# A change to a kernel

A Trainium2 kernel in raw Bass. Each change is traced through the code before it is run; then its result is given, and at the end why.

## The inputs

From the reference program:

~~~python
kernel_name = 'mk_gnn_ffn_d1_gnn_r8_481e9d'
~~~

The reference program's inputs, by name, type and shape:

~~~text
x: float32 [12500, 256]
src: int32 [200000]
dst: int32 [200000]
edge_weight: float32 [200000]
L0_gnn_W1: float32 [256, 256]
L0_gnn_b1: float32 [256]
L0_gnn_W2: float32 [256, 256]
L0_gnn_b2: float32 [256]
L0_ffn_W1: float32 [256, 1024]
L0_ffn_b1: float32 [1024]
L0_ffn_Wg: float32 [1024, 8]
L0_ffn_bg: float32 [8]
L0_ffn_Wd: float32 [8, 1024, 256]
L0_ffn_bd: float32 [8, 256]
~~~

## The kernel

This version passes the check below. Parts that the changes do not touch are left out, as marked.

~~~python
import concourse.bass as bass
from concourse import mybir
from contextlib import ExitStack
P = 128
def bass_gnn_then_routed_ffn(
    nc: bass.Bass,
    x: bass.AP,
    src: bass.AP,
    dst: bass.AP,
    edge_weight: bass.AP,
    gnn_W1: bass.AP,
    gnn_b1: bass.AP,
# ... lines 13 to 16 left out
    ffn_Wg: bass.AP,
    ffn_bg: bass.AP,
    ffn_Wd: bass.AP,
# ... lines 20 to 26 stand in the diff
    HID = ffn_W1.shape[1]
    NX = ffn_Wg.shape[1]
    KC = C // P
    KH = HID // P
    T = 4
    GE = T * P
    W = 96
    SLOTS = 8
    HALF = SLOTS // 2
    ITERS = -(-E // (GE * SLOTS))
    NG = ITERS * SLOTS
    NH = NG // HALF
    NB = -(-N // P)
    LAST = N - (NB - 1) * P
    NPAD = NB * P
    LEAD = 2
    DEPTH = 5
    AGG = NPAD + W
    GCH = -(-NG // P)
    TBL = NG + 8
    FULL_ROWS = E // GE
    LAST_EDGES = E - FULL_ROWS * GE
    BODY = (GCH - 1) * P
    TAILG = NG - BODY
    NT = NB + NX - 1
    QB = 4
    RING = 2 * QB
    LB = 7
    PAY = HID + C
    FAR = float(NT * P)
    PG = P + NX
    PERB = 512 // PG
    FUSED = 2 * PERB
# ... lines 60 to 76 stand in the diff
            return ctx.enter_context(nc.sbuf_tensor(name, shape, dt))
        def ps(name, shape):
            return ctx.enter_context(nc.psum_tensor(name, shape, f32))
        def sem(name):
            return ctx.enter_context(nc.semaphore(name))
        aggT = sb("aggT", [P, KC, AGG])
# ... lines 83 to 89 stand in the diff
        cur = sb("cur", [P, T])
        woff = sb("woff", [P, KWIN + 1])
        regs = sb("regs", [1, NH, 4], i32)
        wins = sb("wins", [1, NG, 2], i32)
        wg1 = sb("wg1", [P, KC, C])
        wg2 = sb("wg2", [P, KC, C])
        w1 = sb("w1", [P, KC, HID])
        identg = sb("identg", [P, KH, PG])
        b1col = sb("b1col", [P, KH])
        brow = sb("brow", [P, 2 * C + NX])
        zb = sb("zb", [P, C])
        ident = sb("ident", [P, P])
# ... lines 102 to 108 stand in the diff
        rstd = sb("rstd", [P, LNB, T])
        nmr = sb("nmr", [P, LNB, T])
        zeros = sb("zeros", [P, KC, P])
# ... lines 112 to 115 left out
        HT = work[:, 0:HID].rearrange("p (k n) -> p k n", k=KH)
        hid = work[:, HID:2 * HID].rearrange("p (k n) -> p k n", k=KH)
        payh = work[:, 2 * HID:3 * HID]
        w0 = 3 * HID
        xnT = work[:, w0:w0 + C].rearrange("p (k n) -> p k n", k=KC)
        xn2, x1, xb = (work[:, w0 + C * n:w0 + C * (n + 1)] for n in (1, 2, 3))
        hout = payh[:, 0:C]
        bstat = sb("bstat", [P, 6])
        bmv = sb("bmv", [P, 2])
        bstd = sb("bstd", [P, 2])
        lgpart = sb("lgpart", [P, 2, NX])
# ... lines 127 to 138 stand in the diff
            v = flat[:, n * RW:(n + 1) * RW]
            return (v if dt is f32 else v.bitcast(dt)).rearrange("p (c e) -> p c e", c=GCH)
        rdst_i, rsrc_i, rwgt, rdst, rsrc, rrel = table(0, i32), table(1, i32), table(2), table(3), table(4), table(5)
        def gvec(n, dt=f32):
            v = flat[:, 6 * RW + n * GCH:6 * RW + (n + 1) * GCH]
            return v if dt is f32 else v.bitcast(dt)
        def grow(n, dt=f32):
            v = work[0:1, n * GCH * P:(n + 1) * GCH * P]
# ... lines 147 to 157 left out
        payx = flat[:, o2 + QB * C:o2 + QB * C + QB * PAY].rearrange("p (b f) -> p b f", b=QB)
# ... lines 159 to 166 left out
        pA = ps("pA", [P, 2, 512])
# ... lines 168 to 171 left out
        pOV = pZ[:, C:C + KC * W]
        pROW = (pC[0:1, 0:NG], pC[0:1, 512:512 + NG], pT[0:1, 0:NG])
        pL = pT[:, 0:2 * NT]
        pF = pC[:, :].rearrange("p (b n) -> p b n", b=2)[:, :, 0:PERB * PG].rearrange("p b (c g) -> p b c g", g=PG)
        pLG = pA[:, 1, KC * W:KC * W + NX]
        block = ctx.enter_context(nc.Block())
# ... lines 178 to 184 stand in the diff
        s_tchain = sem("dve_table_step")
        s_float = sem("edge_rows_float")
        s_tT = sem("table_transposed")
# ... lines 188 to 192 left out
        s_xin = [sem(f"x_loaded_{i}") for i in range(SLOTS)]
        s_xst = [sem(f"xn_stored_{i}") for i in range(SLOTS)]
# ... lines 195 to 199 left out
        s_na = sem("normalised_by_act")
        s_np = sem("normalised_by_pool")
        s_aggclear = sem("aggT_cleared")
# ... lines 203 to 208 stand in the diff
        s_ovS = [sem(f"overflow_S_ready_{l}") for l in range(2)]
        s_ovmm = [sem(f"overflow_multiplied_{l}") for l in range(2)]
        s_ovadd = [sem(f"overflow_added_{l}") for l in range(2)]
        s_ovc = [sem(f"overflow_window_moved_{l}") for l in range(2)]
        s_stage = [sem(f"block_staged_{l}") for l in range(2)]
        s_z = [sem(f"Z_ready_{l}") for l in range(2)]
        s_zexp = [sem(f"Z_exp_ready_{l}") for l in range(2)]
# ... lines 216 to 222 stand in the diff
        s_xb = sem("x_block_loaded")
        s_tick = sem("dve_tick_step")
# ... lines 225 to 233 left out
        s_lgp = sem("logits_parts_ready")
        s_lg = sem("logits_copied")
# ... lines 236 to 242 stand in the diff
        s_oh = sem("choice_ready")
        s_rank = sem("ranks_ready")
# ... lines 245 to 260 left out
        def need(eng, semaphore, value):
            if isinstance(value, int) and value < 1:
                return
            eng.wait_ge(semaphore, value)
        def hold(eng, semaphore, value):
            if isinstance(value, int) and value < 1:
                return
            eng.wait_ge(semaphore, value)
            if not isinstance(value, int):
                eng.sem_inc(s_held[eng.engine], 1)
        class Steps:
            def __init__(self, eng, semaphore):
                self.eng, self.sem, self.base, self.n = eng, semaphore, 0, 0
            def then(self, ins, own=False):
                self.n += 1
                ins.then_inc(self.sem, 1)
                (hold if own else need)(self.eng, self.sem, self.base + self.n)
# ... lines 278 to 285 left out
        def block_of(j):
            return bass.ds(j * -P + (NB - 1) * P, P)
        def flows(k, j):
            return not isinstance(j, int) or j - k < NB
        def half_flags(eng, h):
            v = eng.value_load(regs[0:1, bass.ds(h, 1), 0], min_val=0, max_val=(1 << 17) - 1)
            return v >> 16, (v >> 8) & 255, v & 255
        def overflow_windows(eng, g):
            ws = eng.value_load(wins[0:1, bass.ds(g, 1), 0], min_val=0, max_val=NG * P)
            we = eng.value_load(wins[0:1, bass.ds(g, 1), 1], min_val=0, max_val=NG * P)
            return ws, we
        def ticks(eng, start, end, tick):
            with eng.If(start < end):
# ... lines 299 to 304 stand in the diff
                return x[bass.ds(c * (T * P), T * P), :].rearrange("(t p) f -> p t f", p=P)
            def xn_chunk(c):
                return xn_d[bass.ds(c * (T * P), T * P), :].rearrange("(t p) f -> p t f", p=P)
            AHEAD = SLOTS - 2
            for c in range(2):
                sp.dma_start(rows[:, c, :, :], x_chunk(c)).then_inc(s_xin[c], 16)
            sp.wait_ge(s_rows_clear, 3)
            for to, frm in ((rdst_i, dst), (rsrc_i, src), (rwgt, edge_weight)):
                sp.dma_start(to[:, 0:GCH - 1, :],
                             frm[0:BODY * GE].rearrange("(c p e) -> p c e", p=P, e=GE)).then_inc(s_rows, 16)
                sp.dma_start(to[0:FULL_ROWS - BODY, GCH - 1, :],
                             frm[BODY * GE:FULL_ROWS * GE].rearrange("(p e) -> p e", e=GE)).then_inc(s_rows, 16)
                sp.dma_start(to[FULL_ROWS - BODY:FULL_ROWS - BODY + 1, GCH - 1, 0:LAST_EDGES],
                             frm[FULL_ROWS * GE:E].rearrange("(a e) -> a e", a=1)).then_inc(s_rows, 16)
            for c in range(2, AHEAD):
                sp.dma_start(rows[:, c, :, :], x_chunk(c)).then_inc(s_xin[c], 16)
            for i in runs(sp, LNI):
                for s in range(SLOTS):
                    c = SLOTS * i + s
                    to = (s + AHEAD) % SLOTS
                    if not isinstance(i, int) or c + AHEAD <= LNC:
                        need(sp, s_xst[to], 16 * (i + 1 if s >= 2 else i))
                        if isinstance(i, int) and c + AHEAD == LNC:
                            sp.dma_start(rows[:, to, 0, :], x[LNC * T * P:(NB - 1) * P, :]).then_inc(s_xin[to], 16)
                            sp.dma_start(rows[0:LAST, to, 1, :], x[(NB - 1) * P:N, :]).then_inc(s_xin[to], 16)
                        else:
                            sp.dma_start(rows[:, to, :, :], x_chunk(c + AHEAD)).then_inc(s_xin[to], 16)
# ... lines 332 to 334 left out
                    sp.dma_start(xn_chunk(c), rows[:, s, :, :]).then_inc(s_xst[s], 16)
            sp.wait_ge(s_nd, LNC + 1)
            sp.wait_ge(s_na, LNC + 1)
            sp.dma_start(xn_d[LNC * T * P:(NB - 1) * P, :], rows[:, 0, 0, :]).then_inc(s_xst[0], 16)
            sp.dma_start(xn_d[(NB - 1) * P:N, :], rows[0:LAST, 0, 1, :]).then_inc(s_xst[0], 16)
            for to, frm in ((wg1, gnn_W1), (wg2, gnn_W2), (w1, ffn_W1),
                            (identg[:, :, P:PG], ffn_Wg)):
                sp.dma_start(to[:, :, :], frm.rearrange("(k p) n -> p k n", p=P)).then_inc(s_w, 16)
            for at, frm in ((0, gnn_b1), (C, gnn_b2), (2 * C, ffn_bg)):
                n = frm.shape[0]
                sp.dma_start(brow[:, at:at + n], frm.rearrange("(a n) -> a n", a=1).to_broadcast([P, n]))\
# ... lines 346 to 388 stand in the diff
                             ffn_Wd[:, k * P:(k + 1) * P, :].rearrange("x p c -> p x c")).then_inc(s_wd, 16)
            sp.dma_start(bd, ffn_bd.rearrange("x (a c) -> a (x c)", a=1).to_broadcast([P, NX * C])).then_inc(s_wd, 16)
            sp.wait_ge(s_out[0], 16 * (NT // QB + 1))
            for q in range(1, QB):
                sp.wait_ge(s_out[q], 16 * (NT // QB))
        @block.gpsimd
        def _(pool):
            pool.memset(rdst_i[0:TAILG, GCH - 1, :], N - 1).then_inc(s_rows_clear, 1)
            pool.memset(rsrc_i[0:TAILG, GCH - 1, :], 0).then_inc(s_rows_clear, 1)
            pool.memset(rwgt[0:TAILG, GCH - 1, :], 0.0).then_inc(s_rows_clear, 1)
            pool.memset(ones[:, :], 1.0).then_inc(s_const, 1)
            pool.wait_ge(s_const, 1)
            pool.affine_select(out=ident[:, :], in_=ones[:, :], compare_op=ALU.is_equal, fill=0.0, base=0,
                               pattern=[[-1, P]], channel_multiplier=1).then_inc(s_const, 1)
            pool.affine_select(out=flip[:, :], in_=ones[:, :], compare_op=ALU.is_equal, fill=0.0, base=-(P - 1),
                               pattern=[[1, P]], channel_multiplier=1).then_inc(s_const, 1)
            pool.affine_select(out=before[:, :], in_=ones[:, :], compare_op=ALU.is_gt, fill=0.0, base=0,
# ... lines 406 to 414 stand in the diff
            for i in runs(pool, LNI):
                for s in range(SLOTS):
                    c = SLOTS * i + s
                    hold(pool, s_nmr, c + 1)
# ... lines 419 to 437 stand in the diff
                                .then_inc(s_gath[layer][s], 16)
            for i in runs(pool, NB // (2 * LB)):
                for n in range(2):
                    c = 2 * i + n
                    hold(pool, s_lmm, c - 1)
                    hold(pool, s_in, c + 1)
# ... lines 444 to 454 stand in the diff
                pool.indirect_dma_start(out, bass.IndirectOffsetOnAxis(ids[:, r:r + 1], 0), obuf[:, q, :],
                                        None, bounds_check=N - 1, oob_is_err=False).then_inc(s_out[q], 16)
            for q in range(QB):
                gather(q, q, q)
            for i in runs(pool, NT // RING):
# ... lines 460 to 466 left out
        def _(act):
            def copy_table(n):
# ... lines 469 to 471 left out
                at = NG - c * P - cnt
# ... lines 473 to 475 left out
            def root(c, par, n):
                act.wait_ge(s_var, c + 1)
                act.activation(std[:, par, 0:n], mv[:, par, 0:n, 1], ACT.Sqrt, bias=epsc[:, :]).then_inc(s_std, 1)
            def normalise(c, slot, par, n):
                act.wait_ge(s_nmr, c + 1)
                for t in range(1, max(n - 1, 2)):
                    last = act.activation(rows[:, slot, t, :], rows[:, slot, t, :], ACT.Identity,
                                          bias=nmr[:, par, t:t + 1], scale=rstd[:, par, t:t + 1])
                last.then_inc(s_na, 1)
            for i in runs(act, LNI):
# ... lines 486 to 491 stand in the diff
                        normalise(c - 1, (s - 1) % SLOTS, (s - 1) % LNB, T)
            root(LNC, 0, LTAIL)
            normalise(LNC - 1, SLOTS - 1, LNB - 1, T)
            normalise(LNC, 0, 0, LTAIL)
            act.wait_ge(s_tcopied, 3 * GCH)
            act.wait_ge(s_const, NCONST)
            act.wait_ge(s_grow, 1)
            act.activation(aggT[:, 1, :], zeros[:, 0, 0:1].to_broadcast([P, AGG]), ACT.Copy).then_inc(s_aggclear, 1)
# ... lines 500 to 505 left out
            def exponent(layer, j):
                act.wait_ge(s_zb[layer], j + 2)
                act.wait_ge(s_elu[layer], j + 1)
# ... lines 509 to 511 left out
            def tick1(j, h):
                if flows(0, j):
                    stage_block(0, j, h)
                exponent(0, j)
# ... lines 516 to 521 stand in the diff
                if flows(1, j):
                    exponent(1, j)
                if flows(2, j):
                    act.wait_ge(s_var2, j + 1)
# ... lines 526 to 532 stand in the diff
                if flows(4, j):
# ... lines 534 to 547 stand in the diff
                tick2(j, None)
            act.wait_ge(s_dlog, 1)
# ... lines 550 to 561 left out
        def _(dve):
# ... lines 563 to 565 left out
            dve.wait_ge(s_const, 3)
            v.tensor_copy(identg[:, :, 0:P], ident[:, :].unsqueeze(1).to_broadcast([P, KH, P])).then_inc(s_const, 1)
            def tables():
                dve.wait_ge(s_rows, 9 * 16)
                parts = ((P, slice(0, GCH - 1)), (TAILG, slice(GCH - 1, GCH)))
                for n, c in parts:
                    v.tensor_copy(rsrc[0:n, c, :], rsrc_i[0:n, c, :]).then_inc(s_float, 1)
                    tc.then(v.tensor_copy(rdst[0:n, c, :], rdst_i[0:n, c, :]))
                LO, HI, D, Q = gvec(0), gvec(1), gvec(2), gvec(3)
                Di, Qi, NVi = gvec(5, i32), gvec(6, i32), gvec(7, i32)
                tc.then(v.memset(flat[:, 6 * RW:6 * RW + 2 * GCH], 0.0))
# ... lines 577 to 582 stand in the diff
                     .then_inc(s_float, 1)
                assert W == 96
# ... lines 585 to 593 left out
            def statistics(c, slot, par, n):
                for t in range(n):
                    last = v.bn_stats(stats[:, par, t, :], rows[:, slot, t, :])
                lnc.then(last, own=True)
                for t in range(n):
                    last = v.bn_aggr(mv[:, par, t, :], stats[:, par, t, :])
                last.then_inc(s_var, 1)
            def scales(c, slot, par, n):
                dve.wait_ge(s_std, c + 1)
                lnc.then(v.reciprocal(rstd[:, par, 0:n], std[:, par, 0:n]))
                v.scalar_tensor_tensor(out=nmr[:, par, 0:n], in0=mv[:, par, 0:n, 0], scalar=-1.0,
                                       in1=rstd[:, par, 0:n], op0=ALU.mult, op1=ALU.mult).then_inc(s_nmr, 1)
# ... lines 606 to 621 left out
            dve.wait_ge(s_xin[0], 16 * (LNI + 2))
            dve.wait_ge(s_na, LNC - (LNB - 1))
            dve.wait_ge(s_np, LNC - (LNB - 1))
            statistics(LNC, 0, 0, LTAIL)
            scales(LNC - 1, SLOTS - 1, LNB - 1, T)
            scales(LNC, 0, 0, LTAIL)
            def stage_idx(layer, h, half):
                v.tensor_copy(idx[:, half, :, :], tsrc[:, :, bass.ds(h * HALF, HALF)].rearrange("p t g -> p g t"))\
                 .then_inc(s_idx[layer], 1)
            dve.wait_ge(s_tcopied, 3 * GCH)
# ... lines 632 to 637 stand in the diff
            tc.then(v.tensor_copy(LOr[:, 0:NG], pROW[0]))
            tc.then(v.tensor_copy(HIr[:, 0:NG], pROW[1]))
            tc.then(v.tensor_copy(NVf[:, 0:NG], pROW[2]))
            tc.then(v.tensor_tensor_scan(INC[:, 0:NG], NVf[:, 0:NG], NVf[:, 0:NG], 0.0, ALU.add, ALU.bypass))
            tc.then(v.tensor_tensor(STA[:, 0:NG], INC[:, 0:NG], NVf[:, 0:NG], ALU.subtract))
            for r, frm in ((0, STA), (1, INC)):
                tc.then(v.tensor_copy(wins[0:1, :, r], frm[:, 0:NG]))
            LO4 = LOr[:, 0:NG].rearrange("o (h g) -> o h g", g=HALF)
# ... lines 646 to 675 left out
            for sm in (s_zb[0], s_zb[1], s_xn2, s_hb, s_elu[0], s_elu[1], s_var2, s_xTc, s_lg):
                dve.sem_inc(sm, 1)
            dve.sem_inc(s_o, 2)
            dve.wait_ge(s_const, NCONST)
            dve.wait_ge(s_tcopied, 3 * GCH)
# ... lines 681 to 683 left out
            def build_S(layer, g, half):
                dve.wait_ge(s_mm[layer], g + (SLOTS - 1))
                for t in range(T):
                    last = v.tensor_scalar(S[:, half, t, :], iota_w[:, :], tdst[:, t, bass.ds(g, 1)],
                                           twgt[:, t, bass.ds(g, 1)], ALU.is_equal, ALU.mult)
                last.then_inc(s_S[layer], 1)
            def overflow(layer, g, base):
                ws, we = overflow_windows(dve, g)
                with dve.If(ws < we):
                    with dve.Fori(ws, we) as w:
                        k = within(w - ws + 1, 1, KWIN)
                        v.tensor_scalar(cur[:, :], tdst[:, :, bass.ds(g, 1)].rearrange("p t g -> p (t g)"),
                                        woff[:, bass.ds(k, 1)], None, ALU.subtract).then_inc(s_ovc[layer], 1)
                        dve.wait_ge(s_ovc[layer], w + 1)
                        for t in range(T):
                            last = v.tensor_scalar(Sov[:, t, :], iota_w[:, :], cur[:, t:t + 1],
                                                   twgt[:, t, bass.ds(g, 1)], ALU.is_equal, ALU.mult)
                        last.then_inc(s_ovS[layer], 1)
                        dve.wait_ge(s_ovmm[layer], w + 1)
                        at = within(base + k * W, 0, N - 1)
# ... lines 704 to 707 left out
            def edges_half(layer, h, with_overflow):
                for u in range(HALF):
                    g = HALF * h + u
                    if u % 2 == 0:
                        pair = dve.value_load(regs[0:1, bass.ds(h, 1), 1 + u // 2], min_val=0,
                                              max_val=(1 << 2 * PACK) - 1)
                        bases = [nc.s_assert_within(one, 0, N - 1, skip_runtime_bounds_check_because=
                                                    "a dst is below the number of nodes")
                                 for one in (pair & ((1 << PACK) - 1), pair >> PACK)]
                    hold(dve, s_add[layer], g + 2)
                    if with_overflow:
                        overflow(layer, g, bases[u % 2])
                    dve.wait_ge(s_mm[layer], g + 1 + SLOTS)
                    to = aggT[:, :, bass.ds(bases[u % 2], W)]
                    v.tensor_tensor(to, to, pA[:, u % 2, 0:KC * W].rearrange("p (k n) -> p k n", k=KC), ALU.add)\
                     .then_inc(s_add[layer], 1)
                    build_S(layer, g + 2, u % 2)
            def z_biased(layer, j):
                dve.wait_ge(s_z[layer], j + 1)
                dve.wait_ge(s_zexp[layer], j + 1)
                dve.wait_ge(s_elu[layer], j + 1)
                v.tensor_tensor(zb[:, :], pZ[:, 0:C], brow[:, layer * C:(layer + 1) * C], ALU.add)\
                 .then_inc(s_zb[layer], 1)
            def elu(layer, j, to):
# ... lines 732 to 738 stand in the diff
            def tick1(j):
                z_biased(0, j)
                elu(0, j, hout).then_inc(s_elu[0], 1)
                if flows(0, j):
                    dve.wait_ge(s_blkclear, j + 1)
            bc = Steps(dve, s_tick)
            def tick2(j):
                bc.base, bc.n = 3 * j, 0
# ... lines 747 to 757 left out
                if flows(1, j):
                    bc.then(elu(1, j, zb[:, :]))
                if flows(2, j):
                    dve.wait_ge(s_std2, j + 2)
                    bc.then(v.reciprocal(bstd[:, 1:2], bstd[:, 0:1]))
                    dve.wait_ge(s_xT, j + 1)
# ... lines 764 to 770 stand in the diff
                    bc.then(v.bn_stats(bstat[:, :], x1), own=True)
                    v.bn_aggr(bmv[:, :], bstat[:, :]).then_inc(s_var2, 1)
                dve.wait_ge(s_payc, j + 2)
                hold(dve, s_log, j + 2)
# ... lines 775 to 778 left out
                v.tensor_tensor(LG[:, bass.ds(j * -1 + (NB - 1 + DEPTH), 1), :].rearrange("p b e -> p (b e)"), lgpart[:, 0, :],
                                lgpart[:, 1, :], ALU.add).then_inc(s_lg, 1)
            for layer in range(2):
                if layer:
# ... lines 783 to 789 stand in the diff
                for half in range(2):
                    build_S(layer, half, half)
                with dve.Fori(0, ITERS) as i:
                    for half in range(2):
                        h = 2 * i + half
                        ovf, start, end = half_flags(dve, h)
                        with dve.If(ovf > 0):
                            edges_half(layer, h, True)
# ... lines 798 to 806 left out
            dve.wait_ge(s_lg, NB + DEPTH + 1)
            dve.wait_ge(s_mm[1], NG + SLOTS)
            lg = LG[:, 0:NB, :]
            DL, EX, SC, OH, CNT, INC, PL = (gate(n) for n in range(7))
# ... lines 811 to 831 left out
            HB = NB // 2
# ... lines 833 to 835 left out
            for e in range(NX):
                last = v.tensor_tensor_scan(INC[:, :, e], CNT[:, :, e], CNT[:, :, e], 0.0, ALU.add, ALU.bypass)
            gc.then(last)
            gc.then(v.tensor_tensor(PL, INC, CNT, ALU.subtract))
            n_e, tiles, ends, starts, first = (zexp[:, 8 * n:8 * n + NX] for n in range(5))
# ... lines 841 to 850 left out
            for n in range(2):
                half = PL[:, n * HB:(n + 1) * HB, :]
# ... lines 853 to 898 left out
            def output(t, q):
                ec = dve.value_load(etab[0:1, bass.ds(t, 1)], min_val=0, max_val=(NX - 1) * C)
                dve.wait_ge(s_y, t + 3)
                v.tensor_tensor(obuf[:, q, :], pA[:, q % 2, 0:C], bd[:, bass.ds(ec, C)], ALU.add).then_inc(s_yb, 1)
                dve.wait_ge(s_yb, t + 1)
                v.scalar_tensor_tensor(out=obuf[:, q, :], in0=obuf[:, q, :], scalar=lists[:, 1, bass.ds(t, 1)],
                                       in1=payx[:, q, HID:PAY], op0=ALU.mult, op1=ALU.add).then_inc(s_o, 1)
# ... lines 906 to 914 left out
            dve.wait_ge(s_out[0], 16 * (NT // QB))
            output(NT - 1, 0)
        @block.tensor
        def _(pe):
            mm = nc.tensor.matmul
            for layer in range(2):
                pe.sem_inc(s_mm[layer], SLOTS)
            pe.wait_ge(s_const, 3)
            pe.wait_ge(s_gvec, 1)
            for c in range(GCH):
                cnt = P if c < GCH - 1 else TAILG
                at = NG - c * P - cnt
                for to, vector in zip(pROW, (gvec(0), gvec(1), gvec(3))):
                    last = mm(to[:, at:at + cnt], vector[0:cnt, c:c + 1], flip[0:cnt, P - cnt:P],
                              start=True, stop=True)
            last.then_inc(s_grow, 1)
            pe.wait_ge(s_float, 2 + GCH)
            pe.wait_ge(s_rows, 9 * 16)
            n = 0
            for rowtable in (rrel, rsrc, rwgt):
                for c in range(GCH):
                    cnt = P if c < GCH - 1 else TAILG
                    need(pe, s_tcopied, n - 1)
                    for t in range(T):
                        at = (n % 2) * 512 + t * P
                        last = mm(pB[:, at:at + cnt], rowtable[0:cnt, c, t * P:(t + 1) * P],
                                  flip[0:cnt, P - cnt:P], start=True, stop=True)
                    last.then_inc(s_tT, 1)
                    n += 1
            pe.wait_ge(s_tcopied, 3 * GCH)
            pe.wait_ge(s_regs, 1)
            pe.wait_ge(s_const, NCONST)
# ... lines 947 to 956 stand in the diff
                wg = (wg1, wg2)[layer]
                pe.wait_ge(s_stage[layer], j + 2)
                pe.wait_ge(s_zb[layer], j + 2)
                for k in range(KC):
                    last = mm(pZ[:, 0:C], stage[:, k, :], wg[:, k, :], start=(k == 0), stop=(k == KC - 1))
                last.then_inc(s_z[layer], 1)
            def tick1(j):
                z_part(0, j)
            def tick2(j):
                if flows(4, j - 1):
                    pe.wait_ge(s_gelu, j + 1)
                pe.wait_ge(s_payc, j + 1)
# ... lines 969 to 972 left out
                for m in range(FUSED, KH):
                    at = C + (m - FUSED) * P
                    last = nc.tensor.transpose(pT[:, at:at + P], HT[:, m, :], ident[:, :])
                last.then_inc(s_hback, 1)
                for m in range(FUSED, KH):
                    last = mm(pLG, HT[:, m, :], identg[:, m, P:PG], start=(m == FUSED), stop=(m == KH - 1))
                last.then_inc(s_log, 1)
                if flows(3, j):
                    pe.wait_ge(s_hb, j + 2)
                    for m in range(KH):
                        for k in range(KC):
                            last = mm(pB[:, m * P:(m + 1) * P], w1[:, k, m * P:(m + 1) * P], xnT[:, k, :],
                                      start=(k == 0), stop=(k == KC - 1))
                    last.then_inc(s_hT, 1)
                if flows(0, j):
                    z_part(1, j)
                if flows(2, j):
                    pe.wait_ge(s_xn2, j + 2)
                    pe.wait_ge(s_payc, j + 2)
                    for k in range(KC):
# ... lines 993 to 1022 stand in the diff
            pe.wait_ge(s_payc, NB + DEPTH + 1)
            pe.wait_ge(s_hb, NB + 5)
            HB = NB // 2
            for to, what in ((pB, before), (pC, ones)):
                for n in range(2):
                    last = mm(to[:, n * 512:n * 512 + HB * NX], what[:, :],
                              gate(3)[:, n * HB:(n + 1) * HB, :].rearrange("p b e -> p (b e)"), start=True, stop=True)
            last.then_inc(s_rank, 1)
            pe.wait_ge(s_xTc, NB + 3)
            for i in runs(pe, NB // (2 * LB)):
                for n in range(2):
                    pe.wait_ge(s_tile, 2 * i + n + 1)
                    pe.wait_ge(s_tgate, 2 * i + n + 1)
                    for k in range(LB):
                        outer = isinstance(i, int)
                        last = mm(pL, lane_is[:, n, k, :], tile_is[:, n, k, :, :].rearrange("p v n -> p (v n)"),
                                  start=(outer and i == 0 and n == 0 and k == 0),
                                  stop=(outer and i > 0 and n == 1 and k == LB - 1))
                    last.then_inc(s_lmm, 1)
            pe.wait_ge(s_wd, 16 * (KH + 1))
            pe.wait_ge(s_etr, 1)
            def transpose_tile(i, q):
                pe.wait_ge(s_pg[q], 16 * (i + 1))
                for m in range(KH):
                    last = nc.tensor.transpose((pB, pC)[q % 2][:, m * P:(m + 1) * P],
                                               payx[:, q, m * P:(m + 1) * P], ident[:, :])
                last.then_inc(s_eT, 1)
            def expert(t, q):
# ... lines 1051 to 1054 left out
                for m in range(KH):
                    last = mm(pA[:, q % 2, 0:C], HTx[:, q % 2, m, :], wdk[:, m, bass.ds(ec, C)],
                              start=(m == 0), stop=(m == KH - 1))
                last.then_inc(s_y, 1)
# ... lines 1059 to 1082 left out
~~~

## The check

Each version is built for the chip and then run in the instruction-level simulator with its race detector on. The run must end, and the outputs must be finite and agree with the reference within bounds. A version can fail by a data race, a semaphore race, a deadlock, NaN or inf, wrong values, a read of memory that it has not written, or a refusal by the build. The simulator fills memory that was never written with NaN and refuses most reads of bytes that still belong to an earlier tile.

## Change 1, to the kernel above

~~~diff
--- before.py
+++ after.py
@@ -20,7 +20,7 @@
     ffn_bd: bass.AP,
     out: bass.AP,
 ):
-    f32, i32 = mybir.dt.float32, mybir.dt.int32
+    f32, i32, i16, u8 = mybir.dt.float32, mybir.dt.int32, mybir.dt.int16, mybir.dt.uint8
     ALU, ACT, AX = mybir.AluOpType, mybir.ActivationFunctionType, mybir.AxisListType
     N, C = x.shape
     E = dst.shape[0]
@@ -60,17 +60,24 @@
     EPS = 1e-5
     PACK = 14
     KWIN = (N - 1) // W
+    XT = T - 1
+    XSP, XACT, XREGS = 88, 40, 32
+    XPAD = 2 * SLOTS
+    ROWB = 4 * C
     LNC = NB // T
     LNI = LNC // SLOTS
     LNB = 4
     LTAIL = NB - LNC * T
     assert NH - 1 + LEAD >= NB
+    assert N < (1 << 15) and XSP + XACT == P and FULL_ROWS >= NG - SLOTS and NG - SLOTS == BODY
     assert SLOTS == 2 * HALF and HALF == 4 and NB < 256 and NPAD < (1 << PACK)
     assert NB % (2 * LB) == 0 and C + (KH - FUSED) * P <= 512 and 0 < TAILG <= 32 and FULL_ROWS > BODY
     assert LNC == LNI * SLOTS and SLOTS % LNB == 0 and 3 * GCH <= LNC and LTAIL == 2 and NT % RING == 1 and NH < P
     xn_d = nc.dram_tensor("xn_scratch", [N, C], f32, kind="Internal").ap()
-    h1_d = nc.dram_tensor("h1_scratch", [NPAD, C], f32, kind="Internal").ap()
-    pay_d = nc.dram_tensor("pay_scratch", [NPAD, PAY], f32, kind="Internal").ap()
+    h1_d = nc.dram_tensor("h1_scratch", [NPAD + P, C], f32, kind="Internal").ap()
+    pay_d = nc.dram_tensor("pay_scratch", [NPAD + DEPTH * P, PAY], f32, kind="Internal").ap()
+    xp_d = nc.dram_tensor("x_padded", [NPAD, C], f32, kind="Internal").ap()
+    xoff_d = nc.dram_tensor("row_offsets", [XPAD + NG, P], i32, kind="Internal").ap()
     ctx = ExitStack()
     with ctx:
         def sb(name, shape, dt=f32):
@@ -83,7 +90,7 @@
         rows = sb("rows", [P, SLOTS, T, C])
         tdst = sb("tdst", [P, T, TBL])
         twgt = sb("twgt", [P, T, TBL])
-        tsrc = sb("tsrc", [P, T, TBL])
+        tsrc = sb("tsrc", [P, T, TBL], i16)
         idx = sb("idx", [P, 2, HALF, T], i32)
         S = sb("S", [P, 2, T, W])
         Sov = sb("Sov", [P, T, W])
@@ -102,7 +109,6 @@
         flip = sb("flip", [P, P])
         ones = sb("ones", [P, P])
         before = sb("before", [P, P])
-        iota_w = sb("iota_w", [P, W])
         stats = sb("stats", [P, LNB, T, 6])
         mv = sb("mv", [P, LNB, T, 2])
         std = sb("std", [P, LNB, T])
@@ -127,12 +133,14 @@
         LG = sb("LG", [P, NB + DEPTH, NX])
         epsc = sb("epsc", [P, 1])
         prefer = sb("prefer", [P, NX])
-        tnum = sb("tnum", [P, NT])
         iota_p = sb("iota_p", [P, P])
+        iota_w, tnum = iota_p[:, 0:W], iota_p[:, 0:NT]
         node = sb("node", [P, NB])
         lists = sb("lists", [P, 2, NT])
         ids = sb("ids", [P, RING], i32)
         etab = sb("etab", [1, NT], i32)
+        xrow = sb("xrow", [P, C])
+        xoff = [sb(f"xoff_{e}", [1, n], i32) for e, n in (("sp", XSP), ("act", XACT))]
         flat = aggT[:, :, :].rearrange("p k n -> p (k n)")
         RW = GCH * GE
         def table(n, dt=f32):
@@ -178,7 +186,7 @@
         s_held = {e.engine: sem(f"held_{n}") for n, e in
                   (("sync", nc.sync), ("pool", nc.gpsimd), ("dve", nc.vector), ("act", nc.scalar))}
         s_const = sem("constants_ready")
-        NCONST = 12
+        NCONST = 10
         s_rows_clear = sem("edge_rows_padded")
         s_rows = sem("edge_rows_loaded")
         s_w = sem("weights_loaded")
@@ -203,6 +211,11 @@
         s_blkclear = sem("aggT_block_cleared")
         s_idx = [sem(f"indices_staged_{l}") for l in range(2)]
         s_gath = [[sem(f"rows_gathered_{l}_{i}") for i in range(SLOTS)] for l in range(2)]
+        s_xoff = sem("row_offsets_ready")
+        s_xoffst = sem("row_offsets_stored")
+        s_xpad = sem("x_padded_stored")
+        s_ring = [[sem(f"row_offsets_loaded_{l}_{e}") for e in ("sp", "act")] for l in range(2)]
+        s_xrow = [[sem(f"single_rows_loaded_{l}_{e}") for e in ("sp", "act")] for l in range(2)]
         s_S = [sem(f"S_ready_{l}") for l in range(2)]
         s_mm = [sem(f"group_multiplied_{l}") for l in range(2)]
         s_add = [sem(f"group_added_{l}") for l in range(2)]
@@ -216,7 +229,6 @@
         s_zb = [sem(f"Z_biased_{l}") for l in range(2)]
         s_zneg = [sem(f"Z_negative_part_{l}") for l in range(2)]
         s_elu = [sem(f"elu_ready_{l}") for l in range(2)]
-        s_free = [sem(f"elu_store_done_{l}") for l in range(2)]
         s_eln = [sem(f"elu_step_{l}") for l in range(2)]
         s_h1st = sem("h1_stored")
         s_x1st = sem("x1_stored")
@@ -236,7 +248,6 @@
         s_hback = sem("hidden_transposed_back")
         s_payc = sem("hidden_rows_copied")
         s_payst = sem("hidden_rows_stored")
-        s_payfree = sem("hidden_rows_store_done")
         s_gate = sem("dve_gate_step")
         s_dlog = sem("logits_less_max_ready")
         s_gexp = sem("gate_exp_ready")
@@ -299,6 +310,47 @@
                 with eng.Fori(start, end) as j:
                     tick(nc.s_assert_within(j, 0, NB - 1, skip_runtime_bounds_check_because=
                                             "the table's last end is the number of blocks"))
+        def pairs(eng, body):
+            with eng.Fori(0, ITERS // 2) as q:
+                for par in range(2):
+                    body(2 * q + par, par)
+            body(ITERS - 1, (ITERS - 1) % 2)
+        def source_stored(eng, layer):
+            if layer == 0:
+                eng.wait_ge(s_xst[0], 16 * (LNI + 2))
+                for s in range(1, SLOTS):
+                    eng.wait_ge(s_xst[s], 16 * LNI)
+            else:
+                eng.wait_ge(s_h1st, 16 * (NB + 2))
+        def row_buffer(par):
+            return xrow[:, :] if par else rows[:, SLOTS - 1, XT, :]
+        def load_offsets(eng, layer, who, i):
+            n, lane = (XSP, XACT)[who], (0, XSP)[who]
+            row = i * -SLOTS + (XPAD + NG - SLOTS)
+            eng.dma_start(xoff[who][:, :], xoff_d[bass.ds(row, 1), lane:lane + n]).then_inc(s_ring[layer][who], 16)
+        def single_rows(eng, layer, who, i, par, first, last):
+            n, lane = (XSP, XACT)[who], (0, XSP)[who]
+            source = (xn_d, h1_d)[layer].rearrange("n c -> (n c)").bitcast(u8)
+            to = row_buffer(par).bitcast(u8)
+            for at in range(first, last, XREGS):
+                upto = min(at + XREGS, last)
+                if at == 0:
+                    hold(eng, s_mm[layer], SLOTS * i + 1)
+                    hold(eng, s_ring[layer][who], 16 * (i + 1))
+                _, values = nc.values_load_multi_w_load_instructions(
+                    xoff[who][0:1, at:upto], engines=[eng.engine], min_val=0, max_val=(N - 1) * ROWB,
+                    skip_runtime_bounds_check_because="a src is a node's number")
+                if at == 0:
+                    hold(eng, s_xrow[layer][who], 16 * (i * n + 1))
+                if upto == n:
+                    load_offsets(eng, layer, who, i + 1)
+                for k, v in enumerate(values, lane + at):
+                    eng.dma_start(to[k:k + 1, :], source[bass.ds(v, ROWB)].rearrange("(a n) -> a n", a=1))\
+                       .then_inc(s_xrow[layer][who], 16)
+        def start_rows(eng, layer, who):
+            eng.sem_inc(s_xrow[layer][who], 16)
+            load_offsets(eng, layer, who, 0)
+            source_stored(eng, layer)
         @block.sync
         def _(sp):
             def x_chunk(c):
@@ -346,43 +398,13 @@
                   .then_inc(s_w, 16)
             with nc.allow_non_contiguous_dma(reason="1024 bias values, once"):
                 sp.dma_start(b1col[:, :], ffn_b1.rearrange("(k p) -> p k", p=P)).then_inc(s_w, 16)
-            sp.sem_inc(s_free[0], 1)
-            sp.wait_ge(s_elu[0], 2)
-            sp.sem_inc(s_free[0], 1)
-            with sp.Fori(0, NB) as b:
-                sp.wait_ge(s_elu[0], b + 3)
-                sp.dma_start(h1_d[block_of(b), :], hout).then_inc(s_h1st, 16)
-                sp.wait_ge(s_h1st, 16 * (b + 1))
-                sp.sem_inc(s_free[0], 1)
-            sp.sem_inc(s_free[1], 1)
-            sp.sem_inc(s_payfree, 1)
-            sp.wait_ge(s_elu[1], 1)
-            def load_x(j):
-                if isinstance(j, int) and j == 0:
-                    sp.dma_start(xb[0:LAST, :], x[(NB - 1) * P:N, :]).then_inc(s_xb, 16)
-                else:
-                    sp.dma_start(xb, x[block_of(j), :]).then_inc(s_xb, 16)
-            load_x(0)
-            def blocks_io(j, load=None, x1_rows=True, hidden_rows=True):
-                if x1_rows or load is not None:
-                    sp.wait_ge(s_elu[1], j + 2)
-                if load is not None:
-                    load()
-                if x1_rows:
-                    sp.dma_start(pay_d[block_of(j - 1), HID:PAY], x1).then_inc(s_x1st, 16)
-                    sp.wait_ge(s_x1st, 16 * j)
-                sp.sem_inc(s_free[1], 1)
-                sp.wait_ge(s_payc, j + 2)
-                if hidden_rows:
-                    sp.dma_start(pay_d[block_of(j - DEPTH), 0:HID], payh).then_inc(s_payst, 16)
-                    sp.wait_ge(s_payst, 16 * (j - DEPTH + 1))
-                sp.sem_inc(s_payfree, 1)
-            for j in range(DEPTH):
-                blocks_io(j, lambda: load_x(j), x1_rows=j > 0, hidden_rows=False)
-            with sp.Fori(DEPTH, NB) as j:
-                blocks_io(j, lambda: load_x(j))
-            for j in range(NB, NB + DEPTH):
-                blocks_io(j, x1_rows=j == NB)
+            sp.dma_start(xp_d[0:N, :], x[:, :]).then_inc(s_xpad, 16)
+            sp.dma_start(xp_d[N:NPAD, :], x[0:NPAD - N, :]).then_inc(s_xpad, 16)
+            sp.wait_ge(s_xoffst, 3 * 16)
+            for layer in range(2):
+                start_rows(sp, layer, 0)
+                pairs(sp, lambda i, par: single_rows(sp, layer, 0, i, par, 0, XSP))
+                sp.wait_ge(s_ring[layer][0], 16 * (ITERS + 1))
             sp.wait_ge(s_stage[1], NB + 1)
             for k in range(KH):
                 sp.dma_start(wdk[:, k, :].rearrange("p (x c) -> p x c", x=NX),
@@ -406,9 +428,9 @@
                                pattern=[[1, P]], channel_multiplier=-1).then_inc(s_const, 1)
             for t in (tdst, twgt, tsrc):
                 pool.memset(t[:, :, NG:TBL], 0.0).then_inc(s_tbl_clear, 1)
-            for to, pattern, base, per_lane in ((iota_w, [[1, W]], 0, 0), (woff, [[W, KWIN + 1]], 0, 0),
+            for to, pattern, base, per_lane in ((woff, [[W, KWIN + 1]], 0, 0),
                                                 (prefer, [[-1, NX]], NX, 0), (iota_p, [[1, P]], 0, 0),
-                                                (tnum, [[1, NT]], 0, 0), (node, [[P, NB]], 0, 1)):
+                                                (node, [[P, NB]], 0, 1)):
                 pool.iota(to[:, :], pattern, base=base, channel_multiplier=per_lane,
                           allow_small_or_imprecise_dtypes=True).then_inc(s_const, 1)
             pool.memset(zeros[:, :, :], 0.0).then_inc(s_const, 1)
@@ -419,19 +441,14 @@
                     pool.tensor_scalar(rows[:, s, T - 1, :], rows[:, s, T - 1, :], mv[:, s % LNB, T - 1, 0:1],
                                        rstd[:, s % LNB, T - 1:T], ALU.subtract, ALU.mult).then_inc(s_np, 1)
             for layer, source in ((0, xn_d), (1, h1_d)):
-                if layer == 0:
-                    pool.wait_ge(s_xst[0], 16 * (LNI + 2))
-                    for s in range(1, SLOTS):
-                        pool.wait_ge(s_xst[s], 16 * LNI)
-                else:
-                    pool.wait_ge(s_h1st, 16 * NB)
+                source_stored(pool, layer)
                 with pool.Fori(0, ITERS) as i:
                     for s in range(SLOTS):
                         g = SLOTS * i + s
                         if s % HALF == 0:
                             hold(pool, s_idx[layer], 2 * i + s // HALF + 1)
                         hold(pool, s_mm[layer], g + 1)
-                        for t in range(T):
+                        for t in range(XT if s == SLOTS - 1 else T):
                             at = idx[:, s // HALF, s % HALF, t:t + 1]
                             pool.indirect_dma_start(rows[:, s, t, :], None, source,
                                                     bass.IndirectOffsetOnAxis(at, 0))\
@@ -444,11 +461,11 @@
                     pool.tensor_tensor(tile_is[:, n, :, 1, :], in_tile[:, n, :, :],
                                        per_node(4)[:, bass.ds(c * LB, LB)].unsqueeze(2).to_broadcast([P, LB, NT]),
                                        ALU.mult).then_inc(s_tgate, 1)
-            pool.wait_ge(s_payst, 16 * NB)
-            pool.wait_ge(s_x1st, 16 * NB)
+            pool.wait_ge(s_payst, 16 * (NB + DEPTH + 1))
+            pool.wait_ge(s_x1st, 16 * (NB + 2))
             def gather(t, q, r):
                 hold(pool, s_ids, t + 1)
-                pool.indirect_dma_start(payx[:, q, :], None, pay_d,
+                pool.indirect_dma_start(payx[:, q, :], None, pay_d[0:NPAD, :],
                                         bass.IndirectOffsetOnAxis(ids[:, r:r + 1], 0)).then_inc(s_pg[q], 16)
             def scatter(t, q, r):
                 hold(pool, s_o, t + 3)
@@ -486,6 +503,14 @@
                 for s in range(SLOTS):
                     c = SLOTS * i + s
                     root(c, s % LNB, T)
+                    if isinstance(c, int) and c == LNC - SLOTS:
+                        act.wait_ge(s_xoff, 2)
+                        act.dma_start(xoff_d[XPAD:XPAD + BODY, :].rearrange("(c p) e -> p c e", p=P),
+                                      rsrc_i[:, 0:GCH - 1, XT * P:T * P]).then_inc(s_xoffst, 16)
+                        act.dma_start(xoff_d[XPAD + BODY:XPAD + NG, :],
+                                      rsrc_i[0:TAILG, GCH - 1, XT * P:T * P]).then_inc(s_xoffst, 16)
+                        act.wait_ge(s_const, NCONST)
+                        act.dma_start(xoff_d[0:XPAD, :].bitcast(f32), zeros[0:XPAD, 0, :]).then_inc(s_xoffst, 16)
                     if isinstance(c, int) and c >= LNC - 3 * GCH:
                         copy_table(c - (LNC - 3 * GCH))
                     if not (isinstance(c, int) and c == 0):
@@ -516,6 +541,8 @@
                 if flows(0, j):
                     hold(act, s_stage[0], j + 2)
                     act.activation(aggT[:, :, block_of(j)], zeros[:, :, :], ACT.Copy).then_inc(s_blkclear, 1)
+                act.wait_ge(s_elu[0], j + 2)
+                act.dma_start(h1_d[block_of(j - 1), :], hout).then_inc(s_h1st, 16)
             def tick2(j, h):
                 if flows(0, j):
                     stage_block(1, j, h)
@@ -526,7 +553,7 @@
                     act.wait_ge(s_xn2, j + 1)
                     act.activation(bstd[:, 0:1], bmv[:, 1:2], ACT.Sqrt, bias=epsc[:, :]).then_inc(s_std2, 1)
                 act.wait_ge(s_hback, j + 2)
-                act.wait_ge(s_payfree, j + 1)
+                act.wait_ge(s_payst, 16 * (j + 1))
                 act.activation(payh[:, 0:FUSED * P].rearrange("p (b c n) -> p b c n", b=2, n=P), pF[:, :, :, 0:P],
                                ACT.Copy)
                 act.activation(payh[:, FUSED * P:], pT[:, C:C + (KH - FUSED) * P], ACT.Copy).then_inc(s_payc, 1)
@@ -534,14 +561,33 @@
                     act.wait_ge(s_hb, j + 2)
                     act.wait_ge(s_log, j + 2)
                     act.activation(HT, hid, ACT.Gelu).then_inc(s_gelu, 1)
+                act.wait_ge(s_payc, j + 2)
+                act.dma_start(pay_d[block_of(j - DEPTH), 0:HID], payh).then_inc(s_payst, 16)
+                if flows(1, j):
+                    act.wait_ge(s_elu[1], j + 2)
+                    act.dma_start(pay_d[block_of(j - 1), HID:PAY], x1).then_inc(s_x1st, 16)
+                if flows(0, j):
+                    act.dma_start(xb, xp_d[block_of(j), :]).then_inc(s_xb, 16)
             for sm in (s_stage[0], s_zexp[0], s_stage[1], s_zexp[1], s_std2, s_gelu, s_payc):
                 act.sem_inc(sm, 1)
+            for sm in (s_h1st, s_x1st, s_payst):
+                act.sem_inc(sm, 16)
+            def iteration(layer, i, par):
+                for half in range(2):
+                    if not isinstance(i, int):
+                        single_rows(act, layer, 1, i + 1, 1 - par, half * XACT // 2, (half + 1) * XACT // 2)
+                    h = 2 * i + half
+                    _, start, end = half_flags(act, h)
+                    ticks(act, start, end, lambda j: (tick1, tick2)[layer](j, h))
+            act.wait_ge(s_xoffst, 3 * 16)
+            act.wait_ge(s_xpad, 2 * 16)
             for layer in range(2):
-                with act.Fori(0, ITERS) as i:
-                    for half in range(2):
-                        h = 2 * i + half
-                        _, start, end = half_flags(act, h)
-                        ticks(act, start, end, lambda j: (tick1, tick2)[layer](j, h))
+                start_rows(act, layer, 1)
+                if layer:
+                    act.dma_start(xb, xp_d[block_of(0), :]).then_inc(s_xb, 16)
+                single_rows(act, layer, 1, 0, 0, 0, XACT)
+                pairs(act, lambda i, par: iteration(layer, i, par))
+                act.wait_ge(s_ring[layer][1], 16 * (ITERS + 1))
                 if layer == 0:
                     tick1(NB, None)
             for j in range(NB, NB + DEPTH):
@@ -577,6 +623,9 @@
                 for n, c in parts:
                     v.tensor_reduce(LO[0:n, c], rdst[0:n, c, :], axis=AX.X, op=ALU.min)
                     tc.then(v.tensor_reduce(HI[0:n, c], rdst[0:n, c, :], axis=AX.X, op=ALU.max))
+                for n, c in parts:
+                    mine = rsrc_i[0:n, c, XT * P:T * P]
+                    v.tensor_scalar(mine, mine, ROWB.bit_length() - 1, None, ALU.logical_shift_left).then_inc(s_xoff, 1)
                 for c in range(GCH):
                     n = P if c < GCH - 1 else TAILG
                     v.tensor_scalar(rrel[0:n, c, :], rdst[0:n, c, :], LO[0:n, c:c + 1], None, ALU.subtract)\
@@ -632,6 +681,7 @@
             for half in range(2):
                 stage_idx(0, half, half)
             dve.wait_ge(s_grow, 1)
+            dve.wait_ge(s_xoffst, 3 * 16)
             v.memset(aggT[:, 0, :], 0.0).then_inc(s_aggclear, 1)
             dve.wait_ge(s_grow, 1)
             LOr, HIr, NVf, INC, STA = grow(1, i32), grow(0), grow(2), grow(3), grow(4)
@@ -732,7 +782,7 @@
                 dve.wait_ge(s_zexp[layer], j + 2)
                 v.tensor_scalar(zexp[:, :], zexp[:, :], -1.0, None, ALU.add).then_inc(s_eln[layer], 1)
                 if layer == 0:
-                    dve.wait_ge(s_free[0], j + 1)
+                    dve.wait_ge(s_h1st, 16 * (j + 1))
                 dve.wait_ge(s_eln[layer], j + 1)
                 return v.scalar_tensor_tensor(out=to, in0=zb[:, :], scalar=0.0, in1=zexp[:, :],
                                               op0=ALU.max, op1=ALU.add)
@@ -764,7 +814,7 @@
                     v.tensor_scalar(xn2, x1, bmv[:, 0:1], bstd[:, 1:2], ALU.subtract, ALU.mult).then_inc(s_xn2, 1)
                 if flows(1, j):
                     dve.wait_ge(s_xb, 16 * (j + 1))
-                    dve.wait_ge(s_free[1], j + 1)
+                    dve.wait_ge(s_x1st, 16 * (j + 1))
                     dve.wait_ge(s_xn2, j + 2)
                     v.tensor_tensor(x1, zb[:, :], xb, ALU.add).then_inc(s_elu[1], 1)
                     dve.wait_ge(s_elu[1], j + 2)
@@ -783,7 +833,7 @@
                     dve.wait_ge(s_blkclear, NB)
                     dve.wait_ge(s_w, 8 * 16)
                     for s in range(SLOTS):
-                        dve.wait_ge(s_gath[0][s], 16 * T * ITERS)
+                        dve.wait_ge(s_gath[0][s], 16 * (T if s < SLOTS - 1 else XT) * ITERS)
                     for half in range(2):
                         stage_idx(layer, half, half)
                 dve.sem_inc(s_add[layer], 2)
@@ -947,10 +997,11 @@
             for sm in (s_xT, s_hT, s_z[0], s_z[1], s_log, s_hback):
                 pe.sem_inc(sm, 1)
             pe.sem_inc(s_y, 2)
-            def products(slot, Sx, to, semaphore):
+            def products(slot, par, Sx, to, semaphore):
                 for k in range(KC):
                     for t in range(T):
-                        last = mm(to[:, k * W:(k + 1) * W], rows[:, slot, t, k * P:(k + 1) * P], Sx[:, t, :],
+                        edge = row_buffer(par) if slot == SLOTS - 1 and t == XT else rows[:, slot, t, :]
+                        last = mm(to[:, k * W:(k + 1) * W], edge[:, k * P:(k + 1) * P], Sx[:, t, :],
                                   start=(t == 0), stop=(t == T - 1))
                 last.then_inc(semaphore, 1)
             def z_part(layer, j):
@@ -993,30 +1044,36 @@
                         last = nc.tensor.transpose(pT[:, k * P:(k + 1) * P], xn2[:, k * P:(k + 1) * P], ident[:, :])
                     last.then_inc(s_xT, 1)
                 pe.wait_ge(s_lg, j + 2)
-            def edges_half(layer, i, h, half, with_overflow):
+            def edges_half(layer, i, par, h, half, with_overflow):
                 for u in range(HALF):
                     s, g = half * HALF + u, HALF * h + u
-                    pe.wait_ge(s_gath[layer][s], 16 * T * (i + 1))
+                    if s == SLOTS - 1:
+                        pe.wait_ge(s_gath[layer][s], 16 * XT * (i + 1))
+                        for who, n in enumerate((XSP, XACT)):
+                            pe.wait_ge(s_xrow[layer][who], 16 * (i * n + n + 1))
+                    else:
+                        pe.wait_ge(s_gath[layer][s], 16 * T * (i + 1))
                     if with_overflow:
                         ws, we = overflow_windows(pe, g)
                         with pe.If(ws < we):
                             with pe.Fori(ws, we) as w:
                                 pe.wait_ge(s_ovS[layer], w + 1)
-                                products(s, Sov, pOV, s_ovmm[layer])
+                                products(s, par, Sov, pOV, s_ovmm[layer])
                     pe.wait_ge(s_S[layer], g + 1)
                     pe.wait_ge(s_add[layer], g + 1)
-                    products(s, S[:, s % 2, :, :], pA[:, s % 2, :], s_mm[layer])
+                    products(s, par, S[:, s % 2, :, :], pA[:, s % 2, :], s_mm[layer])
             pe.wait_ge(s_w, 8 * 16)
+            def iteration(layer, i, par):
+                for half in range(2):
+                    h = 2 * i + half
+                    ovf, start, end = half_flags(pe, h)
+                    with pe.If(ovf > 0):
+                        edges_half(layer, i, par, h, half, True)
+                    with pe.Else():
+                        edges_half(layer, i, par, h, half, False)
+                    ticks(pe, start, end, (tick1, tick2)[layer])
             for layer in range(2):
-                with pe.Fori(0, ITERS) as i:
-                    for half in range(2):
-                        h = 2 * i + half
-                        ovf, start, end = half_flags(pe, h)
-                        with pe.If(ovf > 0):
-                            edges_half(layer, i, h, half, True)
-                        with pe.Else():
-                            edges_half(layer, i, h, half, False)
-                        ticks(pe, start, end, (tick1, tick2)[layer])
+                pairs(pe, lambda i, par: iteration(layer, i, par))
             for j in range(NB, NB + DEPTH):
                 tick2(j)
             pe.wait_ge(s_oh, 1)
~~~

### Trace

1. Hunks in order.
- Dtypes `i16`, `u8`; constants `XT`=3, `XSP`=88, `XACT`=40, `XREGS`=32, `XPAD`=16, `ROWB`.
- `h1_d` grows by one block, `pay_d` by `DEPTH`; new `xp_d`, `xoff_d`.
- `tsrc` becomes int16; `iota_w`, `tnum` become views of `iota_p`; new `xrow`, `xoff`.
- `NCONST` 12 to 10; new `s_xoff`, `s_xoffst`, `s_xpad`, `s_ring`, `s_xrow`; `s_free`, `s_payfree` removed.
- Helpers `pairs`, `source_stored`, `row_buffer`, `load_offsets`, `single_rows`, `start_rows`.
- SP: block stores removed, pad copies and single rows added.
- Pool: two iotas gone, slot 7 gathers three tiles, new final waits.
- ACT: stores `xoff_d`, `h1_d`, `pay_d`, loads `xb`, single rows.
- DVE: shifts `rsrc_i`, new waits. PE: parity buffer, `s_xrow` waits.

2. Sizes. `NB` is a multiple of 14, `LTAIL`=2, `LNC` a multiple of 8, `NPAD` < 16384: `NB`=98, `LNC`=24, `LNI`=3. `NG - SLOTS == BODY` with `NH < P` and `NH+1 >= 98` gives `BODY`=384, `NG`=392, `ITERS`=49, `TAILG`=8, `GCH`=4. `pairs` runs 24 pairs and `body(48, 0)`: 49 trips. Two iotas removed match `NCONST` 10. `NT` = 98+`NX`-1 with `NT % 8 == 1` is 105 for `NX`=8, inside the 128 columns of `iota_p`. DVE waits `s_const` at `NCONST` ahead of `build_S`.

3. Is the shift ordered after the read of `rsrc_i`? `v.tensor_copy(rsrc, rsrc_i)` is followed by `tc.then` on later DVE instructions (copy of `rdst`, memset, reduce), and the VectorE queue is FIFO; the shift follows those waits. ACT waits `s_xoff` 2 at c=16 before storing. `copy_table` starts at c = 24-12 = 12 and needs PE tables, which need `s_float` from `tables()`, so the shift is issued before that point. The overwrite of these bytes, `v.memset(aggT[:, 0, :])`, now has `dve.wait_ge(s_xoffst, 3 * 16)`. ACT's clear of `aggT[:, 1, :]`: `AGG`=12640, `RW`=2048, `rsrc_i` covers 2048 to 4095, so it lies in plane 0 and plane 1 is untouched. Shift by `ROWB.bit_length()-1` equals ×`ROWB` for a power-of-two `C`; `KC`=2 gives 1024.

4. Which row does trip i fetch? `flip` reverses the tables: table column g is edge row `NG-1-g`. Slot 7 of trip i is g = 8i+7, edge row 384-8i. `load_offsets` reads `xoff_d` row 16+384-8i, which holds edge row 384-8i. Trip 0: row 400, from the second store; trip 48: row 16; prefetch for 49: row 8, a zero row from the third store. Lane e of tile 3 matches partition e. Agreement on all three.

5. Ring semaphore. `load_offsets(i+1)` is issued after `hold(s_ring, 16*(i+1))` and after the register loads of the last chunk, so one load is in flight at a time. Loads total 50 on each engine (SP trips 0 to 48; ACT `single_rows(0)` plus i+1 = 1 to 48), matching `16*(ITERS+1)`. For ACT `upto == n` holds only in the call 20 to 40. Layer 1's first load follows the final ring wait. Whether the sequencer's register load is complete before the DMA overwrites `xoff`, the Trainium skill does not say; the values are loaded in program order ahead of the `dma_start`.

6. `s_xrow` against the issuer. Start 16; after trip i the value is 16(n(i+1)+1). The issuer holds at 16(in+1) before issuing trip i, so two trips are never in flight together. First trip: wait 16, met by `sem_inc` alone.

7. `s_xrow` against PE. PE waits `16*(i*n+n+1)` at slot 7 of trip i. Can trip i+1 increments be in flight then? Trip i+1 starts after `s_mm >= 8(i+1)+1`; `s_mm` starts at 8 and group g leaves it at g+9, so this is group 8i, slot 0 of trip i. The issuer can run past PE's wait, but only after itself seeing exactly 16((i+1)n+1), the same value PE waits for. No trip i+1 increment can contribute before trip i has landed; that hold closes it.

8. Row buffer reuse. Trip i writes the parity buffer last read by group 8(i-2)+7 = 8i-9, finished at `s_mm`=8i. The hold asks 8i+1, one more than needed. Trip 0 writes `rows[:, 7, 3]` after `source_stored`, which waits `s_xst[7]`. Layer 1 trip 0 writes parity 0, last read by layer 0 trip 48; `s_mm[1]` ≥ 1 needs PE's `sem_inc`, issued at its start, so that gives no order. `source_stored` waits `s_h1st` 16·100: pre-increment 16 plus 99 stores (j=0..98). The last follows `s_elu[0]` 100, which follows `s_z[0]` 99, a PE matmul after all layer 0 products, and matmuls complete in order. Ordered.

9. Deadlock? ACT in trip i first holds `s_mm >= 8i+9`, slot 0 of trip i. PE reaches it after ticks of trip i-1, which ACT has already served. PE's slot 7 of trip i needs ACT rows issued during trip i-1. In layer 1, ACT's `start_rows` waits for its own stores, the last from `tick1(NB)`; that needs PE's `s_z[0]` 99, and the PE lines print no `tick1(NB)`. PE's loop was likewise printed without one before; `z_biased(0, j)` waits `s_z` j+1 and `s_z` is pre-incremented, so j=98 needs 99, given by `z_part(0, 97)`. That matmul follows PE's groups before it, correcting step 8: order after trip 48 holds if tick 97 lies at the end of half 97. `NH - 1 + LEAD >= NB` (99 ≥ 98) suggests late ticks; the table lines are left out. The last half holds the lowest nodes, so block 0 (j=97) cannot be staged before its groups are added.

10. `s_h1st`. `elu(0, j)` waits 16(j+1): pre-increment plus stores 0..j-1. Store j follows `s_elu[0]` j+2, so one is in flight. j=0 writes `block_of(-1)`, rows 98·128 upward, inside `NPAD+P`. It stores `hout` just written by `elu(0,0)`, whose inputs the passing code already computes. The gather source is now the whole `h1_d`, all 99 blocks written.

11. `s_payst`: 103 stores plus one is `NB+DEPTH+1`=104. j=0 writes `block_of(-5)` = block 102, inside `NPAD+5P`. ACT waits 16(j+1) before rewriting `payh`, and `s_payc` j+2 before storing. `payh` aliases `hout`: the last `h1_d` store is awaited in `start_rows`. `s_x1st`: j=0..98, 99 plus one is `NB+2`. DVE waits 16(j+1) before rewriting `x1`.

12. `xb`. One load before the loop and one per tick j<98, after `s_elu[1]` j+2. Tick j's add waits 16(j+1): block j-1 (block 0 for the dummy tick 0). The load in tick j follows the add that consumed the previous load. `xp_d` is complete by `s_xpad` 32. In ACT's tick j, `s_elu[1]` j+2 is awaited at the end; DVE's add needs, among others, `s_zexp`, `s_std2` and earlier DMAs, while DVE's wait on `s_payc` comes later. No cycle.

13. Build. `values_load_multi` holds up to 32 registers at once inside `Fori`, with offsets and loop state; the register budget is not stated in the Trainium skill. Same-dtype u8 DMAs from SP and ACT need no cast. `tsrc` int16 from the copy in `copy_table` (left out) fits since N < 32768. SBUF grows about 1 KiB for `xrow`, offset by `tsrc` halving and two tensors removed. Semaphores net +7.

14. No printed line yields a certain fault. The riskiest new access is the single-row write into `row_buffer(par)`, closed by `hold(eng, s_mm[layer], SLOTS * i + 1)` and the `s_xrow` hold. Remaining risks: register or dynamic-DMA refusal at build, a flag on the `xoff` reload, or on `s_xrow`. The forecast is a pass.

Verdict before the run: it passes the check (chance of passing: 57 in 100).

### Result

The version passed the check. It also gave the right result on a Trainium2 chip.

## Why change 1 passed

A near version failed with a semaphore race:

~~~text
SemaphoreRace: The program ends on core 0 but no engine of the core is ordered after these semaphore increments. Wait for each on core 0 before the program ends (a plain Pool drain also waits for Pool's own DMAs):
  semaphore $164 row_offsets_loaded_1_sp: SP (I-1956) (incremented it to 800)
  semaphore $165 row_offsets_loaded_1_act: Activation (I-4467) (incremented it to 800)
~~~

From that version to this one:

~~~diff
--- before.py
+++ after.py
@@ -350,6 +350,4 @@
         def start_rows(eng, layer, who):
             eng.sem_inc(s_xrow[layer][who], 16)
-            if layer:
-                eng.wait_ge(s_ring[0][who], 16 * (ITERS + 1))
             load_offsets(eng, layer, who, 0)
             source_stored(eng, layer)
@@ -407,4 +405,5 @@
                 start_rows(sp, layer, 0)
                 pairs(sp, lambda i, par: single_rows(sp, layer, 0, i, par, 0, XSP))
+                sp.wait_ge(s_ring[layer][0], 16 * (ITERS + 1))
             sp.wait_ge(s_stage[1], NB + 1)
             for k in range(KH):
@@ -467,5 +466,5 @@
             def gather(t, q, r):
                 hold(pool, s_ids, t + 1)
-                pool.indirect_dma_start(payx[:, q, :], None, pay_d,
+                pool.indirect_dma_start(payx[:, q, :], None, pay_d[0:NPAD, :],
                                         bass.IndirectOffsetOnAxis(ids[:, r:r + 1], 0)).then_inc(s_pg[q], 16)
             def scatter(t, q, r):
@@ -589,4 +588,5 @@
                 single_rows(act, layer, 1, 0, 0, 0, XACT)
                 pairs(act, lambda i, par: iteration(layer, i, par))
+                act.wait_ge(s_ring[layer][1], 16 * (ITERS + 1))
                 if layer == 0:
                     tick1(NB, None)
~~~

The easiest place to break was the offset prefetch in `single_rows`: `if upto == n: load_offsets(eng, layer, who, i + 1)` fires on the last trip too. The message gives 800 on both engines, 50 loads of 16, which is `16 * (ITERS + 1)` with `ITERS` = 49. Inside the loop, `hold(eng, s_ring[layer][who], 16 * (i + 1))` reaches only 784 at i = 48, so the 50th load, a zero row of `xoff_d`, has no waiter there.

The near version waited for it only in `start_rows`, under `if layer:` and on `s_ring[0][who]`. That covered layer 0 before layer 1 reloaded `xoff`, but left layer 1's last load unwaited. Hence `row_offsets_loaded_1_sp` (I-1956) and `row_offsets_loaded_1_act` (I-4467), both at 800. The rule comes from the message: some engine must be ordered after every DMA's semaphore increment before the program ends.

The passing version places `sp.wait_ge(s_ring[layer][0], 16 * (ITERS + 1))` and `act.wait_ge(s_ring[layer][1], 16 * (ITERS + 1))` after each layer's `pairs`. These cover both layers and still precede the next layer's `load_offsets`. The other differing line, `pay_d[0:NPAD, :]` in `gather`, touches neither ring semaphore.

PE reads rows that have landed because it reads `row_buffer(par)` after `16 * (i * n + n + 1)`, the value the issuer itself holds before issuing trip i+1. The near version on the chip: not run.

The trace in hindsight. Step 5 decided it: 50 loads match `16*(ITERS+1)` = 800, though it read that wait only as ordering layer 1's first load, not as covering the program's end.

Step 13 is false in "Semaphores net +7": 11 added (`s_xoff`, `s_xoffst`, `s_xpad`, four `s_ring`, four `s_xrow`), 3 removed, net +8.

Step 5 is false in that `upto == n` holds "only in the call 20 to 40" for ACT: the first call, `single_rows(act, layer, 1, 0, 0, 0, XACT)`, also reaches it, in its chunk 32 to 40. The count of 50 already includes that load. Step 12's list of what DVE's add needs leaves out the printed `dve.wait_ge(s_xT, j + 1)` ahead of it, which PE's transposes of the tick before satisfy.

Step 9 rested on left-out lines or guesses: the tick table. Step 9's "the PE lines print no `tick1(NB)`" stands; step 8's order after trip 48 stayed argued, not printed.

The result settles the build doubts on registers and dynamic DMAs; the race detector flagged neither the `xoff` reload nor `s_xrow`. The message confirms `ITERS` = 49.

To carry over. When a change adds a prefetch DMA for trip i+1 inside a loop, count its increments against the highest in-loop wait. When SP or ACT starts that DMA and each layer has its own semaphore, some engine must be ordered after the increment of the extra load after the last trip in every layer, the final one included, before the program ends.
